# A change to a kernel

A Trainium2 kernel in raw Bass. Each change is traced through the code before it is run; then its result is given, and at the end why.

## The inputs

From the reference program:

~~~python
kernel_name = 'mk_gnn_ffn_d1_gnn_r16_3cc95a'
~~~

The reference program's inputs, by name, type and shape:

~~~text
x: float32 [625, 768]
src: int32 [10000]
dst: int32 [10000]
L0_gnn_W1: float32 [768, 768]
L0_gnn_b1: float32 [768]
L0_gnn_W2: float32 [768, 768]
L0_gnn_b2: float32 [768]
L0_ffn_ln1_g: float32 [768]
L0_ffn_ln1_b: float32 [768]
L0_ffn_ln2_g: float32 [768]
L0_ffn_ln2_b: float32 [768]
L0_ffn_Wq: float32 [12, 768, 64]
L0_ffn_Wk: float32 [12, 768, 64]
L0_ffn_Wv: float32 [12, 768, 64]
L0_ffn_Wp: float32 [768, 768]
L0_ffn_bp: float32 [768]
L0_ffn_Wg: float32 [768, 8]
L0_ffn_W1: float32 [8, 768, 3072]
L0_ffn_b1: float32 [8, 3072]
L0_ffn_W2: float32 [8, 3072, 768]
L0_ffn_b2: float32 [8, 768]
~~~

## The kernel

This version passes the check below. Parts that the changes do not touch are left out, as marked.

~~~python
from contextlib import ExitStack
import concourse.bass as bass
from concourse import mybir
F32 = mybir.dt.float32
F32R = mybir.dt.float32r
BF16 = mybir.dt.bfloat16
F16 = mybir.dt.float16
I32 = mybir.dt.int32
U32 = mybir.dt.uint32
ALU = mybir.AluOpType
ACT = mybir.ActivationFunctionType
AX = mybir.AxisListType.X
N, D = 625, 768
NE = 10000
H, HS = 12, 64
E, DF = 8, 3072
EPS = 1e-5
P = 125
C = N // P
HALF = 314
NP = 2 * HALF
DC = D // 128
HB = D // 2
PAIRS = H // 2
EC = NE // P
EU = 4
GROUPS = [8, 8, EC // EU - 16]
RADIX = 4096
CAP = 128
K_OVER = N // CAP
TILES = E + K_OVER
CH = 3 * D
FCH = DF // (CH // DC)
FW = CH // DC
JW = FW // 128
SCH = 2 * FCH
AHEAD = 3
SLOTS = 4
RAWS = 4
GNN1, GNN2, WQ, WK, WV, WP = range(6)
FRONT = 12
F_SLOTS, F_RAWS = 3, 2
def pairs(hi_lo_a, hi_lo_b):
    (ah, al), (bh, bl) = hi_lo_a, hi_lo_b
    return ((ah, bh), (ah, bl), (al, bh))
def build(nc, x, src, dst, gW1, gb1, gW2, gb2, ln1_g, ln1_b, ln2_g, ln2_b,
          Wq, Wk, Wv, Wp, bp, Wg, W1, b1, W2, b2, out):
    ctx = ExitStack()
    with ctx:
        def sb(name, shape, dt, stack=ctx):
            return stack.enter_context(nc.sbuf_tensor(name, shape, dt))
        def sem(name):
            return ctx.enter_context(nc.semaphore(name))
        def region(name, size, *variants):
            made = {}
            for variant in variants:
                with ExitStack() as s:
                    for n, shape, dt in variant:
                        made[n] = sb(n, shape, dt, s)
            sb(name, [128, size], F32)
            return made
        x1_d = nc.dram_tensor("x1_d", (N, D), F32, kind="Internal").ap()
        xf_d = nc.dram_tensor("xf_d", (N, D), F32, kind="Internal").ap()
        hs_d = nc.dram_tensor("hs_d", ((TILES + 1) * CAP, D), F32, kind="Internal").ap()
        ys_d = nc.dram_tensor("ys_d", ((TILES + 1) * CAP, D), F32, kind="Internal").ap()
        ident = sb("ident", [128, 128], F32)
        identb = sb("identb", [128, 128], BF16)
        cmask = sb("cmask", [P, 126], BF16)
        before = sb("before", [P, P], BF16)
        onesb = sb("onesb", [P, P], BF16)
        onesf = sb("onesf", [P, 1], F32)
        tri8 = sb("tri8", [P, E, E], F32)
        iota8 = sb("iota8", [P, E], F32)
        capk = sb("capk", [P, K_OVER], F32)
        lnT = sb("lnT", [128, 4 * DC], F32)
        rows = sb("rows", [4 * DC, 128], F32)
        b1T = sb("b1T", [128, E * DF // 128], F32)
        wg = sb("wg", [128, DC, E], F32)
        bc = [sb(f"bc{i}", [P, D], F32) for i in range(2)]
        stats = sb("stats", [P, 2, 6], F32)
        mv = sb("mv", [P, 2], F32)
        rstd = sb("rstd", [P, 1], F32)
        var = sb("var", [P, C], F32)
        root = sb("root", [P, C], F32)
        newt = sb("newt", [P, C], F32)
        dinv = sb("dinv", [P, C], F32)
        dtmp = sb("dtmp", [P, 2, C], F32)
# ... lines 88 to 98 left out
        wlo = [sb(f"wlo{i}", [128, CH], F32R) for i in range(F_SLOTS)]
        RB = 7680
        R0 = region("r0", RB + 512,
                    [("S", [P, C, NP], F32), ("ohs", [P, EU, 626], BF16), ("ohd", [P, EU, HALF], BF16),
                     ("zero", [128, D], F32)],
                    [("agh", [128, DC, NP], F32R), ("agl", [128, DC, NP], F32R)],
                    [("hTh", [128, DC, NP], F32R), ("hTl", [128, DC, NP], F32R)],
# ... lines 106 to 131 left out
        S, ohs, ohd = R0["S"], R0["ohs"], R0["ohd"]
# ... lines 133 to 136 left out
        xn = (R1["xnh"], R1["xnl"])
# ... lines 138 to 140 left out
        cint, clo, chi, ei, ef = (R2[n] for n in ("cint", "clo", "chi", "ei", "ef"))
        iota16 = R2["iota16"]
        Sd = (R2["Sh"], R2["Sl"])
        k_ = (R2["kh"], R2["kl"])
        x2, base = R2["x2"], R2["base"]
        xs, tmp, aff, b1r = R3["xs"], R3["tmp"], R3["aff"], R3["b1r"]
# ... lines 147 to 150 left out
        ps = ctx.enter_context(nc.psum_tensor("ps", [128, 8, 512], F32))
        def two(b, rows_=128):
            return ps[0:rows_, b:b + 2, 0:HALF]
        def wide(b, rows_):
            return ps[0:rows_, b:b + 2, 0:HB]
        def halves(t):
            return t.rearrange("p (a b) -> p a b", a=2)
        def blocks(b, rows_, n, width=128):
            flat = ps[0:rows_, b:b + 2, :].rearrange("p a b -> p (a b)")
            return flat[:, 0:n * 128].rearrange("p (n w) -> p n w", w=128)[:, :, 0:width]
        def turned_parts(u):
            c, nb = u % C, min(u % C + 1, 4)
            parts = [(blocks(4 + u % 2, P, nb, P), 0, nb)]
            if c == 4:
                parts.append((ps[0:P, 6:7, 384:384 + P], 4, 1))
            return parts
        def score_banks(u):
            h, c = divmod(u, C)
            return (c + 2 * (h % 2)) % 4
        def score_rows(u):
            b = score_banks(u)
            if u % C < 4:
                return ps[0:P, b, :]
            return ps[0:P, b:b + 2, :].rearrange("p a b -> p (a b)")
        UNITS = H * C
        s_edges, s_x, s_rows, s_b1r, s_wg, s_bc = (sem(n) for n in
                                                   ("edges_in", "x_in", "rows_in", "b1_in", "wg_in", "bias_in"))
# ... lines 178 to 180 left out
        s_const, s_pool = sem("consts_made"), sem("pool_steps")
        s_raw = [sem(f"raw_in{i}") for i in range(RAWS)]
        s_fhi, s_flo0, s_flo = sem("front_hi"), sem("front_lo_first"), sem("front_lo")
        s_var, s_root = sem("variances_made"), sem("roots_made")
        s_vec, s_act = sem("vector_steps"), sem("scalar_steps")
        s_ef, s_oh, s_ohused = sem("edge_columns"), sem("onehots_made"), sem("onehots_used")
        s_cnt, s_cint, s_cdec = sem("counts_done"), sem("counts_read"), sem("counts_decoded")
        s_S, s_deg, s_dinv, s_Shi, s_Slo = (sem(n) for n in ("adj_made", "deg_done", "dinv_made", "adj_hi", "adj_lo"))
        s_ln0, s_xnh, s_xnl, s_xb = (sem(n) for n in ("x_normed", "xn_hi", "xn_lo", "x_plus_b2"))
        s_misc, s_miscev = sem("vectors_turned"), sem("vectors_read")
        s_agg, s_aggh, s_aggl = sem("aggregated"), sem("agg_hi", ), sem("agg_lo")
        s_xw, s_t, s_hh, s_hl = sem("transformed"), sem("hidden_scaled"), sem("hidden_hi"), sem("hidden_lo")
        s_x1, s_xf, s_n1, s_xfb = sem("x1_made"), sem("xf_made"), sem("n1_made"), sem("xf_plus_bp")
        s_n1T, s_aff, s_hTh, s_hTl, s_pad = (sem(n) for n in ("n1_turned", "h_scaled", "hT_hi", "hT_lo", "hT_padded"))
        s_pj, s_pjh, s_pjl = sem("projected"), sem("projected_hi"), sem("projected_lo")
# ... lines 196 to 218 left out
        def wview(t):
            return t[:, :].rearrange("p (c f) -> p c f", c=3)
        class Count:
            def __init__(self, eng, s):
                self.eng, self.s, self.n = eng, s, 0
            def __call__(self, ins):
                self.n += 1
                ins.then_inc(self.s, 1)
                self.eng.wait_ge(self.s, self.n)
        def split(n):
            return (s_flo0, n) if n <= F_SLOTS else (s_flo, n - F_SLOTS)
        USED = {GNN1: (s_xw, C), GNN2: (s_xw, 2 * C), WQ: (s_pj, PAIRS), WK: (s_pj, 2 * PAIRS),
                WV: (s_pj, 2 * PAIRS + C), WP: (s_wp, C)}
        def raw_value(n):
            total = 0
            for m in range(n % F_RAWS, n + 1, F_RAWS):
                total += 48 if m // 2 in (WQ, WK, WV) else 16
            return total
        FULL = [raw_value(FRONT - 2), raw_value(FRONT - 1), 0, 0]
# ... lines 238 to 291 left out
        def _(g):
            step = Count(g, s_pool)
            gp = nc.gpsimd
            gp.iota(iota16[:, :], pattern=[[1, 626]], base=0, channel_multiplier=0,
                    allow_small_or_imprecise_dtypes=True).then_inc(s_const, 1)
            step(gp.memset(ident[:, :], 0.0))
            gp.affine_select(out=ident[:, :], in_=ident[:, :], compare_op=ALU.not_equal, fill=1.0,
                             base=0, pattern=[[-1, 128]], channel_multiplier=1).then_inc(s_const, 1)
            step(gp.memset(identb[:, :], 0.0))
            gp.affine_select(out=identb[:, :], in_=identb[:, :], compare_op=ALU.not_equal, fill=1.0,
                             base=0, pattern=[[-1, 128]], channel_multiplier=1).then_inc(s_const, 1)
            gp.memset(onesf[:, :], 1.0).then_inc(s_const, 1)
            for i, a in enumerate((gb1, gb2)):
                g.dma_start(bc[i][:, :], row(a).broadcast_to((P, D))).then_inc(s_bc, 16)
            gp.memset(onesb[:, :], 1.0).then_inc(s_const, 1)
            step(gp.memset(cmask[:, :], 0.0))
            gp.affine_select(out=cmask[:, :], in_=cmask[:, :], compare_op=ALU.is_ge, fill=-1e30,
                             base=0, pattern=[[-1, 126]], channel_multiplier=1).then_inc(s_const, 1)
            step(gp.memset(before[:, :], 1.0))
            gp.affine_select(out=before[:, :], in_=before[:, :], compare_op=ALU.is_gt, fill=0.0,
                             base=0, pattern=[[1, P]], channel_multiplier=-1).then_inc(s_const, 1)
            step(gp.memset(tri8[:, :, :], 1.0))
            gp.affine_select(out=tri8[:, :, :], in_=tri8[:, :, :], compare_op=ALU.is_ge, fill=0.0,
                             base=0, pattern=[[1, E], [-1, E]], channel_multiplier=0).then_inc(s_const, 1)
            gp.iota(iota8[:, :], pattern=[[1, E]], base=0, channel_multiplier=0,
                    allow_small_or_imprecise_dtypes=True).then_inc(s_const, 1)
            gp.iota(capk[:, :], pattern=[[CAP, K_OVER]], base=CAP, channel_multiplier=0,
                    allow_small_or_imprecise_dtypes=True).then_inc(s_const, 1)
            for n in range(F_SLOTS):
                g.wait_ge(s_fhi, n + 1)
                gp.tensor_tensor(wlo[n][:, :], raw[n % F_RAWS][:, :], whi[n][:, :], ALU.subtract).then_inc(s_flo0, 1)
            g.wait_ge(s_bc, 32)
            g.wait_ge(s_ln0, C)
            for c in range(C):
                gp.tensor_tensor(xs[:, c, :], xs[:, c, :], bc[1][:, :], ALU.add).then_inc(s_xb, 1)
            g.wait_ge(s_xb, C)
            g.dma_start(bc[1][:, :], row(bp).broadcast_to((P, D))).then_inc(s_bp, 16)
            g.wait_ge(s_bp, 16)
            for c in range(C):
                g.wait_ge(s_n1, c + 1)
                gp.tensor_tensor(xf[:, c, :], xf[:, c, :], bc[1][:, :], ALU.add).then_inc(s_xfb, 1)
            g.dma_start(tok(x1_d), xs[:, :, :]).then_inc(s_x1st, 16)
            g.wait_ge(s_xfb, C)
            g.dma_start(tok(xf_d), xf[:, :, :]).then_inc(s_xfst, 16)
# ... lines 336 to 357 left out
            def tile(t):
                g.wait_ge(s_hgT, t + 1)
                g.dma_start(hs[0:CAP, :], hs_d[bass.ds((t + 1) * CAP, CAP), :]).then_inc(s_hs, 16)
                g.wait_ge(s_yev, 2 * t + 2)
                g.dma_start(ys_d[bass.ds(t * CAP, CAP), :], ysb[0:CAP, :]).then_inc(s_yst, 16)
# ... lines 363 to 379 left out
        def _(a):
            act = nc.scalar
            def hi(out_, in_, s, func=ACT.Copy):
                act.activation(out_, in_, func).then_inc(s, 1)
            roots = [0]
            def root_of(n=1):
                roots[0] += 1
                a.wait_ge(s_var, roots[0])
                act.activation(root[:, 0:n], var[:, 0:n], ACT.Sqrt).then_inc(s_root, 1)
            def front(n):
                if n >= F_SLOTS:
                    a.wait_ge(*USED[(n - F_SLOTS) // 2])
                a.wait_ge(s_raw[n % F_RAWS], raw_value(n))
                hi(whi[n % F_SLOTS][:, :], raw[n % F_RAWS][:, :], s_fhi)
# ... lines 394 to 398 left out
            for g in range(len(GROUPS)):
                a.wait_ge(s_ohused, EU * sum(GROUPS[:g + 1]))
                if g:
                    a.wait_ge(s_cdec, g)
                act.activation(cint[:, :, :], ps[0:P, 0:C, 0:HALF], ACT.Copy).then_inc(s_cint, 1)
                if g == 0:
                    for c in range(C):
                        root_of()
                        a.wait_ge(s_ln0, c + 1)
                        hi(xn[0][:, c, :], tmp[:, c % 2, :], s_xnh)
                    for n in range(3):
                        front(n)
            a.wait_ge(s_misc, 1)
            act.activation(lnT[:, :], ps[:, 6, 0:4 * DC], ACT.Copy).then_inc(s_miscev, 1)
            act.activation(b1T[:, :], ps[:, 6, 128:320], ACT.Copy).then_inc(s_miscev, 1)
            root_of(C)
            a.wait_ge(s_dinv, 1)
            for c in range(C):
                act.activation(Sd[0][:, c, :], S[:, c, :], ACT.Copy, scale=dinv[:, c:c + 1]).then_inc(s_Shi, 1)
            def agg(r):
                for m in range(DC):
                    a.wait_ge(s_agg, r * DC + m + 1)
                    if not r and not m:
                        a.wait_ge(s_Slo, C)
                        a.wait_ge(s_zero, 16 * (TILES + 1 + K_OVER))
                    hi(halves(ag[0][:, m, :]), two(2 * (m % 2)), s_aggh)
            agg(0)
            for c in range(C):
                a.wait_ge(s_t, c + 1)
                hi(xn[0][:, c, :], tmp[:, c % 2, :], s_hh, ACT.Relu)
            front(3)
            front(4)
            agg(1)
            for _ in range(2 * C):
                root_of()
            for c in range(C):
# ... lines 435 to 437 left out
                for m in range(DC):
                    act.activation(aff[:, c % 2, m, :], blocks(2 * (c % 2), 128, DC, P)[:, m, :], ACT.Identity,
                                   scale=lnT[:, m:m + 1], bias=lnT[:, DC + m:DC + m + 1]).then_inc(s_aff, 1)
                a.wait_ge(s_aff, DC * (c + 1))
                hi(hT[0][:, :, c * P:(c + 1) * P], aff[:, c % 2, :, :], s_hTh)
# ... lines 443 to 445 left out
            def project_pairs(r):
                for m in range(PAIRS):
                    a.wait_ge(s_pj, r * PAIRS + m + 1)
                    if not r and not m:
                        a.wait_ge(s_xfst, 16)
                    hi(halves((q, k_)[r][0][:, m, :]), two(2 * (m % 2)), s_pjh)
# ... lines 452 to 463 left out
            def split_hi(n, t):
                if isinstance(t, int) and n < SLOTS:
                    a.wait_ge(*USED[WV if n == 0 else WP])
                else:
                    a.wait_ge(s_used, SCH * t + n + 1 - SLOTS)
                a.wait_ge(s_raw[n % RAWS], (SCH // RAWS * 16) * t + FULL[n % RAWS] + 16 * (n // RAWS + 1))
                hi(whi[n % SLOTS][:, :], raw[n % RAWS][:, :], s_mhi)
            def turned(u):
                h, c = divmod(u, C)
                a.wait_ge(s_tr, u + 1)
                if u == 0:
                    a.wait_ge(s_ptz, 1)
                elif c == 0 and h or c == 2 and h:
                    a.wait_ge(s_pv, 2 * h - 1 + c // 2)
                for place, b0, nb in turned_parts(u):
                    ins = act.activation(pT[0][:, b0:b0 + nb, c * P:(c + 1) * P], place, ACT.Copy)
                ins.then_inc(s_trh, 1)
            def head_out(h):
                r0 = 64 * (h % 2)
                a.wait_ge(s_pv, 2 * h + 2)
                hi(halves(q[0][r0:r0 + 64, h // 2, :]), ps[r0:r0 + 64, 6:8, 0:HALF], s_pvh)
# ... lines 485 to 498 left out
            def h2_turned(c):
                a.wait_ge(s_n2T, c + 1)
                for m in range(DC):
                    act.activation(h2T[:, m, c * P:(c + 1) * P], blocks(0, 128, DC, P)[:, m, :], ACT.Identity,
                                   scale=lnT[:, 2 * DC + m:2 * DC + m + 1],
                                   bias=lnT[:, 3 * DC + m:3 * DC + m + 1]).then_inc(s_h2T, 1)
# ... lines 505 to 514 left out
            def tile_in(n_in, n_a):
                a.wait_ge(s_hgT, n_in)
                for m in range(DC):
                    act.activation(hgf[:, m, :], blocks(6, 128, DC, CAP)[:, m, :], ACT.Identity,
                                   scale=lnT[:, 2 * DC + m:2 * DC + m + 1],
                                   bias=lnT[:, 3 * DC + m:3 * DC + m + 1]).then_inc(s_hga, 1)
                a.wait_ge(s_hga, n_a)
                hi(hg[0][:, :, :], hgf[:, :, :], s_hgh)
# ... lines 523 to 557 left out
        def _(d):
            dve = nc.vector
            step = Count(d, s_vec)
            def lo(out_, in_, hi_, s, relu=False):
                if relu:
                    dve.scalar_tensor_tensor(out_, in_, 0.0, hi_, ALU.max, ALU.subtract).then_inc(s, 1)
                else:
                    dve.tensor_tensor(out_, in_, hi_, ALU.subtract).then_inc(s, 1)
            def front(n):
                d.wait_ge(s_fhi, n + 1)
                lo(wlo[n % F_SLOTS][:, :], raw[n % F_RAWS][:, :], whi[n % F_SLOTS][:, :], s_flo)
            def rsqrt(in_, by, op, out_, n):
                rsqrts[0] += 1
                dve.tensor_scalar(var[:, 0:n], in_, by, None, op).then_inc(s_var, 1)
                d.wait_ge(s_root, rsqrts[0])
                step(dve.reciprocal(root[:, 0:n], root[:, 0:n]))
                step(dve.tensor_tensor(newt[:, 0:n], root[:, 0:n], root[:, 0:n], ALU.mult))
                step(dve.tensor_tensor(newt[:, 0:n], newt[:, 0:n], var[:, 0:n], ALU.mult))
                step(dve.tensor_scalar(newt[:, 0:n], newt[:, 0:n], -0.5, 1.5, ALU.mult, ALU.add))
                step(dve.tensor_tensor(out_, newt[:, 0:n], root[:, 0:n], ALU.mult))
            rsqrts = [0]
            def norm(out_, in_):
                dve.bn_stats(stats[:, 0, :], in_[:, 0:HB])
                step(dve.bn_stats(stats[:, 1, :], in_[:, HB:D]))
                step(dve.bn_aggr(mv[:, :], stats[:, :, :]))
                rsqrt(mv[:, 1:2], EPS, ALU.add, rstd[:, :], 1)
                return dve.tensor_scalar(out_, in_, mv[:, 0:1], rstd[:, :], ALU.subtract, ALU.mult)
            dve.memset(R0["zero"][:, :], 0.0).then_inc(s_zt, 1)
# ... lines 586 to 592 left out
            def onehots(i, first):
                for j in range(EU):
                    at = bass.ds(i * EU + j, 1)
                    if not first:
                        d.wait_ge(s_ohused, EU * i + j - (EU - 1))
                    dve.tensor_scalar(ohs[:, j, :], iota16[:, :], ef[:, 0, at], None, ALU.is_equal)
                    dve.tensor_scalar(ohd[:, j, :], iota16[:, 0:HALF], ef[:, 3, at], ef[:, 2, at],
                                      ALU.is_equal, ALU.mult).then_inc(s_oh, 1)
            def decode(g):
                d.wait_ge(s_cint, g + 1)
                dve.tensor_scalar(clo[:, :, :], cint[:, :, :], RADIX - 1, None, ALU.bitwise_and)
                step(dve.tensor_scalar(chi[:, :, :], cint[:, :, :], 12, None, ALU.logical_shift_right))
                dve.tensor_tensor(S[:, :, 0:HALF], S[:, :, 0:HALF], clo[:, :, :], ALU.add)
                dve.tensor_tensor(S[:, :, HALF:NP], S[:, :, HALF:NP], chi[:, :, :], ALU.add).then_inc(s_cdec, 1)
                d.wait_ge(s_cdec, g + 1)
            d.wait_ge(s_const, 10)
            at = 0
            for g, steps in enumerate(GROUPS):
                if g == 0:
                    onehots(0, True)
                    with d.Fori(1, steps) as i:
                        onehots(i, False)
                    d.wait_ge(s_x, 16)
                    for c in range(C):
                        if c >= 2:
                            d.wait_ge(s_xnl, c - 1)
                        norm(tmp[:, c % 2, :], xs[:, c, :]).then_inc(s_ln0, 1)
                        d.wait_ge(s_xnh, c + 1)
                        lo(xn[1][:, c, :], tmp[:, c % 2, :], xn[0][:, c, :], s_xnl)
                else:
                    with d.Fori(at, at + steps) as i:
                        onehots(i, False)
                at += steps
                decode(g)
            for c in range(C):
                last = dve.tensor_tensor(S[:, c, c * P:(c + 1) * P], S[:, c, c * P:(c + 1) * P],
                                         ident[0:P, 0:P], ALU.add).then_inc(s_S, 1)
            d.wait_ge(s_deg, 1)
            dve.tensor_scalar(dtmp[:, 0, :], ps[0:P, 5, 0:C], 0.0, None, ALU.is_gt)
            rsqrt(ps[0:P, 5, 0:C], 1.0, ALU.max, dtmp[:, 1, :], C)
            dve.tensor_tensor(dinv[:, :], dtmp[:, 0, :], dtmp[:, 1, :], ALU.mult).then_inc(s_dinv, 1)
            d.wait_ge(s_dinv, 1)
            for c in range(C):
                d.wait_ge(s_Shi, c + 1)
                dve.scalar_tensor_tensor(Sd[1][:, c, :], S[:, c, :], dinv[:, c:c + 1], Sd[0][:, c, :],
                                         ALU.mult, ALU.subtract).then_inc(s_Slo, 1)
            def agg(r):
                for m in range(DC):
                    d.wait_ge(s_aggh, r * DC + m + 1)
                    lo(halves(ag[1][:, m, :]), two(2 * (m % 2)), halves(ag[0][:, m, :]), s_aggl)
            agg(0)
            d.wait_ge(s_bc, 32)
            for c in range(C):
                d.wait_ge(s_xw, c + 1)
                if c >= 2:
                    d.wait_ge(s_hl, c - 1)
                dve.scalar_tensor_tensor(tmp[:, c % 2, :].rearrange("p (a b) -> p a b", a=2), wide(4 + 2 * (c % 2), P),
                                         dinv[:, c:c + 1], bc[0][:, :].rearrange("p (a b) -> p a b", a=2),
                                         ALU.mult, ALU.add).then_inc(s_t, 1)
                d.wait_ge(s_hh, c + 1)
                lo(xn[1][:, c, :], tmp[:, c % 2, :], xn[0][:, c, :], s_hl, relu=True)
            front(3)
            front(4)
            agg(1)
            d.wait_ge(s_xb, C)
            for c in range(C):
                d.wait_ge(s_xw, C + c + 1)
                dve.scalar_tensor_tensor(xs[:, c, :].rearrange("p (a b) -> p a b", a=2), wide(4 + 2 * (c % 2), P),
                                         dinv[:, c:c + 1], xs[:, c, :].rearrange("p (a b) -> p a b", a=2),
                                         ALU.mult, ALU.add).then_inc(s_x1, 1)
                d.wait_ge(s_x1, c + 1)
                norm(xf[:, c, :], xs[:, c, :]).then_inc(s_xf, 1)
                d.wait_ge(s_xf, c + 1)
                norm(n1[:, c, :], xf[:, c, :]).then_inc(s_n1, 1)
            for c in range(C):
                rows_ = slice(c * P, (c + 1) * P)
# ... lines 669 to 675 left out
            def project_pairs(r):
                for m in range(PAIRS):
                    d.wait_ge(s_pjh, r * PAIRS + m + 1)
                    lo(halves((q, k_)[r][1][:, m, :]), two(2 * (m % 2)), halves((q, k_)[r][0][:, m, :]), s_pjl)
# ... lines 680 to 696 left out
            def turned(u):
                c = u % C
                d.wait_ge(s_trh, u + 1)
                cols = slice(c * P, (c + 1) * P)
                for place, b0, nb in turned_parts(u):
                    ins = dve.tensor_tensor(pT[1][:, b0:b0 + nb, cols], place,
                                            pT[0][:, b0:b0 + nb, cols], ALU.subtract)
                ins.then_inc(s_trl, 1)
            def head_out(h):
                r0 = 64 * (h % 2)
                d.wait_ge(s_pvh, h + 1)
                lo(halves(q[1][r0:r0 + 64, h // 2, :]), ps[r0:r0 + 64, 6:8, 0:HALF],
                   halves(q[0][r0:r0 + 64, h // 2, :]), s_pvl)
# ... lines 710 to 732 left out
            def split_lo(n, t):
                d.wait_ge(s_mhi, SCH * t + n + 1)
                lo(wlo[n % SLOTS][:, :], raw[n % RAWS][:, :], whi[n % SLOTS][:, :], s_mlo)
# ... lines 736 to 814 left out
            def tile_in(n_h):
                d.wait_ge(s_hgh, n_h)
                lo(hg[1][:, :, :], hgf[:, :, :], hg[0][:, :, :], s_hgl)
# ... lines 818 to 863 left out
        def _(pe):
            mm = nc.tensor.matmul
            def wpart(n, c):
                i = (n + c // 3) % F_SLOTS
                return wview(whi[i])[:, c % 3, :], wview(wlo[i])[:, c % 3, :]
            def count(i, first, last):
                for j in range(EU):
                    pe.wait_ge(s_oh, EU * i + j + 1)
                    for m in range(C):
                        ins = mm(ps[0:P, m, 0:HALF], ohs[:, j, m * P:(m + 1) * P], ohd[:, j, :],
                                 start=first and j == 0, stop=last and j == EU - 1)
                    ins.then_inc(s_ohused, 1)
            at = 0
            for g, steps in enumerate(GROUPS):
                if g:
                    pe.wait_ge(s_cint, g)
                count(at, True, False)
                with pe.Fori(at + 1, at + steps - 1) as i:
                    count(i, False, False)
                count(at + steps - 1, False, True)
                at += steps
                if g == 0:
                    pe.wait_ge(s_const, 10)
                    pe.wait_ge(s_rows, 64)
                    pe.wait_ge(s_b1r, 32)
                    nc.tensor.transpose(ps[:, 6, 0:4 * DC], rows[:, :], ident[0:4 * DC, 0:4 * DC])
                    for i in range(2):
                        ins = nc.tensor.transpose(ps[:, 6, 128 + 96 * i:224 + 96 * i], b1r[:, i, :], ident[0:96, 0:96])
                    ins.then_inc(s_misc, 1)
            pe.wait_ge(s_S, C)
            for c2 in range(C):
                for c in range(C):
                    ins = mm(ps[0:P, 5, c2:c2 + 1], S[:, c, c2 * P:(c2 + 1) * P], onesf[:, :],
                             start=c == 0, stop=c == C - 1)
            ins.then_inc(s_deg, 1)
            def aggregate(r):
                for m in range(DC):
                    if r or m >= 2:
                        pe.wait_ge(s_aggl, r * DC + m - 1)
                    for half in range(2):
                        for c in range(C):
                            xp = [t[:, c, m * 128:(m + 1) * 128] for t in xn]
                            sp_ = [t[:, c, half * HALF:(half + 1) * HALF] for t in Sd]
                            for i, (l, rr) in enumerate(pairs(xp, sp_)):
                                ins = mm(ps[:, 2 * (m % 2) + half, 0:HALF], l, rr,
                                         start=c == 0 and i == 0, stop=c == C - 1 and i == 2)
                    ins.then_inc(s_agg, 1)
            def rows_product(lhs, n, c, bank):
                for half in range(2):
                    for m in range(DC):
                        lp = [t[:, m, c * P:(c + 1) * P] for t in lhs]
                        wp = [t[:, half * HB:(half + 1) * HB] for t in wpart(n, m)]
                        for i, (l, rr) in enumerate(pairs(lp, wp)):
                            ins = mm(ps[0:P, bank + half, 0:HB], l, rr,
                                     start=m == 0 and i == 0, stop=m == DC - 1 and i == 2)
                return ins
            pe.wait_ge(s_xnl, C)
            pe.wait_ge(s_Slo, C)
            pe.wait_ge(s_miscev, 2)
            aggregate(0)
            pe.wait_ge(s_aggl, DC)
            pe.wait_ge(*split(2))
            for c in range(C):
                if c >= 2:
                    pe.wait_ge(s_t, c - 1)
                ins = rows_product(ag, 2 * GNN1, c, 4 + 2 * (c % 2))
                ins.then_inc(s_xw, 1)
            pe.wait_ge(s_hl, C)
            aggregate(1)
            pe.wait_ge(s_aggl, 2 * DC)
            pe.wait_ge(*split(4))
            for c in range(C):
                pe.wait_ge(s_x1, c - 1) if c >= 2 else pe.wait_ge(s_t, C)
                rows_product(ag, 2 * GNN2, c, 4 + 2 * (c % 2)).then_inc(s_xw, 1)
            for c in range(C):
                pe.wait_ge(s_n1, c + 1)
# ... lines 940 to 966 left out
            def scores(u):
                h, c = divmod(u, C)
                r0, m = 64 * (h % 2), h // 2
                n = (c + 1) * P + (c + 1) % 2
                if u >= 3:
                    pe.wait_ge(s_ex, u - 2)
                b = score_banks(u)
                for a0, a1 in ((0, min(n, 512)), (512, n)):
                    if a1 <= a0:
                        continue
                    bank = b + a0 // 512
                    qp = [t[r0:r0 + 64, m, c * P:(c + 1) * P] for t in q]
                    kp = [t[r0:r0 + 64, m, a0:a1] for t in k_]
                    d0, d1 = max(c * P, a0), min(n, a1)
                    for i, (l, rr) in enumerate(pairs(qp, kp)):
                        ins = mm(ps[0:P, bank, 0:a1 - a0], l, rr, start=i == 0, stop=i == 2)
                        if i == 0 and d1 > d0:
                            mm(ps[0:P, bank, d0 - a0:d1 - a0], identb[0:P, 0:P], cmask[:, d0 - c * P:d1 - c * P],
                               start=False, stop=False)
                ins.then_inc(s_sc, 1)
            def turn(u):
                pe.wait_ge(s_nm, u + 1)
                if u >= 2:
                    pe.wait_ge(s_trl, u - 1)
                for place, b0, nb in turned_parts(u):
                    for b in range(nb):
                        ins = nc.tensor.transpose(place[:, b, :],
                                                  pr[:, u % 3, (b0 + b) * P:(b0 + b + 1) * P], ident[0:P, 0:P])
                ins.then_inc(s_tr, 1)
            def values(h, half):
                m = h // 2
                pe.wait_ge(s_trl, C * h + (C if half else 3))
                if h:
                    pe.wait_ge(s_pvl, h)
                parts = []
                for b in range(C):
                    t0 = max(b * P - b % 2, half * HALF)
                    t1 = (half + 1) * HALF
                    if t0 < t1:
                        vp = [t[:, b, m * 128:(m + 1) * 128] for t in v]
                        pp = [t[:, b, t0:t1] for t in pT]
                        parts += [(t0, l, rr) for l, rr in pairs(vp, pp)]
                parts = parts[0:2] + parts[3:] + parts[2:3]
                for i, (t0, l, rr) in enumerate(parts):
                    ins = mm(ps[:, 6 + half, t0 - half * HALF:HALF], l, rr, start=i == 0, stop=i == len(parts) - 1)
                ins.then_inc(s_pv, 1)
            def keep_busy(n):
                for _ in range(n):
                    mm(ps[:, 7, 0:512], k_[0][:, 0, 0:128], k_[0][:, 0, 0:512], start=True, stop=True)
            scores(0)
            for i in range(UNITS + 4):
                if i + 1 < UNITS:
                    scores(i + 1)
                    if i < 4:
                        keep_busy(4)
                if i >= 6 and (i - 6) % C == 0:
                    values((i - 6) // C, 0)
                if 2 <= i < UNITS + 2:
# ... lines 1025 to 1029 left out
            def turn_n2(c):
                pe.wait_ge(s_n2, c + 1)
                if c:
                    pe.wait_ge(s_h2T, DC * c)
                for m in range(DC):
                    ins = nc.tensor.transpose(blocks(0, 128, DC, P)[:, m, :], n2[:, c, m * 128:(m + 1) * 128],
                                              ident[0:P, 0:P])
                ins.then_inc(s_n2T, 1)
            def gate_products(c):
                pe.wait_ge(s_h2T, DC * (c + 1))
                for m in range(DC):
                    ins = mm(ps[0:P, 2, c * E:(c + 1) * E], h2T[:, m, c * P:(c + 1) * P], wg[:, m, :],
                             start=m == 0, stop=m == DC - 1)
                return ins
# ... lines 1044 to 1064 left out
            def tile_in(n_in, n_read):
                pe.wait_ge(s_hs, n_in)
                if n_read is not None:
                    pe.wait_ge(s_hgl, n_read)
                for m in range(DC):
                    ins = nc.tensor.transpose(blocks(6, 128, DC, CAP)[:, m, :], hs[0:CAP, m * 128:(m + 1) * 128],
                                              ident[0:CAP, 0:CAP])
                ins.then_inc(s_hgT, 1)
# ... lines 1073 to 1077 left out
                def turn_hid(k):
                    pe.wait_ge(s_hidev, FCH * t + k + 1)
                    if not first or k >= 2:
                        pe.wait_ge(s_bia, FCH * t + k - 1)
                    for j in range(JW):
                        ins = nc.tensor.transpose(blocks(2 + k % 2, 128, JW, CAP)[:, j, :],
                                                  hid[0:CAP, k % 2, j * 128:(j + 1) * 128], ident[0:CAP, 0:CAP])
                    ins.then_inc(s_hidT, 1)
# ... lines 1086 to 1122 left out
_INS = ["x", "src", "dst", "L0_gnn_W1", "L0_gnn_b1", "L0_gnn_W2", "L0_gnn_b2", "L0_ffn_ln1_g", "L0_ffn_ln1_b",
        "L0_ffn_ln2_g", "L0_ffn_ln2_b", "L0_ffn_Wq", "L0_ffn_Wk", "L0_ffn_Wv", "L0_ffn_Wp", "L0_ffn_bp",
        "L0_ffn_Wg", "L0_ffn_W1", "L0_ffn_b1", "L0_ffn_W2", "L0_ffn_b2"]
def kernel(**inputs):
# ... lines 1127 to 1132 left out
    for name in _INS:
        a = _np.ascontiguousarray(inputs[name])
        arrays[f"in_{name}"] = a
        args.append(nc.dram_tensor(f"in_{name}", a.shape, _mybir.dt.from_np(a.dtype), kind="ExternalInput").ap())
    out = nc.dram_tensor("out_x", (N, D), F32, kind="ExternalOutput").ap()
# ... lines 1138 to 1141 left out
~~~

## The check

Each version is built for the chip and then run in the instruction-level simulator with its race detector on. The run must end, and the outputs must be finite and agree with the reference within bounds. A version can fail by a data race, a semaphore race, a deadlock, NaN or inf, wrong values, a read of memory that it has not written, or a refusal by the build. The simulator fills memory that was never written with NaN and refuses most reads of bytes that still belong to an earlier tile.

## Change 1, to the kernel above

~~~diff
--- before.py
+++ after.py
@@ -22,6 +22,8 @@
 DC = D // 128
 HB = D // 2
 PAIRS = H // 2
+BIG = 4096
+DECODE_BUSY, DEG_BUSY = 40, 10
 EC = NE // P
 EU = 4
 GROUPS = [8, 8, EC // EU - 16]
@@ -68,7 +70,6 @@
         cmask = sb("cmask", [P, 126], BF16)
         before = sb("before", [P, P], BF16)
         onesb = sb("onesb", [P, P], BF16)
-        onesf = sb("onesf", [P, 1], F32)
         tri8 = sb("tri8", [P, E, E], F32)
         iota8 = sb("iota8", [P, E], F32)
         capk = sb("capk", [P, K_OVER], F32)
@@ -77,7 +78,12 @@
         b1T = sb("b1T", [128, E * DF // 128], F32)
         wg = sb("wg", [128, DC, E], F32)
         bc = [sb(f"bc{i}", [P, D], F32) for i in range(2)]
-        stats = sb("stats", [P, 2, 6], F32)
+        onesr = sb("onesr", [P, 2], F32R)
+        big = sb("big", [P, 2], BF16)
+        bigi = sb("bigi", [1, 2], I32)
+        stats = sb("stats", [P, C, 2, 6], F32)
+        mvx = sb("mvx", [P, C, 2], F32)
+        rx = sb("rx", [P, 2, C], F32)
         mv = sb("mv", [P, 2], F32)
         rstd = sb("rstd", [P, 1], F32)
         var = sb("var", [P, C], F32)
@@ -99,7 +105,7 @@
         wlo = [sb(f"wlo{i}", [128, CH], F32R) for i in range(F_SLOTS)]
         RB = 7680
         R0 = region("r0", RB + 512,
-                    [("S", [P, C, NP], F32), ("ohs", [P, EU, 626], BF16), ("ohd", [P, EU, HALF], BF16),
+                    [("S", [P, C, NP], I32), ("ohs", [P, EU, 626], BF16), ("ohd", [P, EU, HALF], BF16),
                      ("zero", [128, D], F32)],
                     [("agh", [128, DC, NP], F32R), ("agl", [128, DC, NP], F32R)],
                     [("hTh", [128, DC, NP], F32R), ("hTl", [128, DC, NP], F32R)],
@@ -184,12 +190,13 @@
         s_var, s_root = sem("variances_made"), sem("roots_made")
         s_vec, s_act = sem("vector_steps"), sem("scalar_steps")
         s_ef, s_oh, s_ohused = sem("edge_columns"), sem("onehots_made"), sem("onehots_used")
-        s_cnt, s_cint, s_cdec = sem("counts_done"), sem("counts_read"), sem("counts_decoded")
+        s_cint, s_cdec, s_cadd = sem("counts_read"), sem("counts_decoded"), sem("counts_added")
+        s_busy, s_big, s_bigs, s_bigi = (sem(n) for n in ("ones_made", "big_marked", "big_summed", "big_known"))
         s_S, s_deg, s_dinv, s_Shi, s_Slo = (sem(n) for n in ("adj_made", "deg_done", "dinv_made", "adj_hi", "adj_lo"))
         s_ln0, s_xnh, s_xnl, s_xb = (sem(n) for n in ("x_normed", "xn_hi", "xn_lo", "x_plus_b2"))
         s_misc, s_miscev = sem("vectors_turned"), sem("vectors_read")
         s_agg, s_aggh, s_aggl = sem("aggregated"), sem("agg_hi", ), sem("agg_lo")
-        s_xw, s_t, s_hh, s_hl = sem("transformed"), sem("hidden_scaled"), sem("hidden_hi"), sem("hidden_lo")
+        s_tb, s_xw, s_t, s_hh, s_hl = sem("hidden_biased"), sem("transformed"), sem("hidden_scaled"), sem("hidden_hi"), sem("hidden_lo")
         s_x1, s_xf, s_n1, s_xfb = sem("x1_made"), sem("xf_made"), sem("n1_made"), sem("xf_plus_bp")
         s_n1T, s_aff, s_hTh, s_hTl, s_pad = (sem(n) for n in ("n1_turned", "h_scaled", "hT_hi", "hT_lo", "hT_padded"))
         s_pj, s_pjh, s_pjl = sem("projected"), sem("projected_hi"), sem("projected_lo")
@@ -300,7 +307,6 @@
             step(gp.memset(identb[:, :], 0.0))
             gp.affine_select(out=identb[:, :], in_=identb[:, :], compare_op=ALU.not_equal, fill=1.0,
                              base=0, pattern=[[-1, 128]], channel_multiplier=1).then_inc(s_const, 1)
-            gp.memset(onesf[:, :], 1.0).then_inc(s_const, 1)
             for i, a in enumerate((gb1, gb2)):
                 g.dma_start(bc[i][:, :], row(a).broadcast_to((P, D))).then_inc(s_bc, 16)
             gp.memset(onesb[:, :], 1.0).then_inc(s_const, 1)
@@ -317,7 +323,13 @@
                     allow_small_or_imprecise_dtypes=True).then_inc(s_const, 1)
             gp.iota(capk[:, :], pattern=[[CAP, K_OVER]], base=CAP, channel_multiplier=0,
                     allow_small_or_imprecise_dtypes=True).then_inc(s_const, 1)
+            def add_counts(gr):
+                g.wait_ge(s_cdec, gr + 1)
+                gp.tensor_tensor(S[:, :, 0:HALF], S[:, :, 0:HALF], clo[:, :, :], ALU.add)
+                gp.tensor_tensor(S[:, :, HALF:NP], S[:, :, HALF:NP], chi[:, :, :], ALU.add).then_inc(s_cadd, 1)
             for n in range(F_SLOTS):
+                if n < len(GROUPS) - 1:
+                    add_counts(n)
                 g.wait_ge(s_fhi, n + 1)
                 gp.tensor_tensor(wlo[n][:, :], raw[n % F_RAWS][:, :], whi[n][:, :], ALU.subtract).then_inc(s_flo0, 1)
             g.wait_ge(s_bc, 32)
@@ -402,19 +414,21 @@
                     a.wait_ge(s_cdec, g)
                 act.activation(cint[:, :, :], ps[0:P, 0:C, 0:HALF], ACT.Copy).then_inc(s_cint, 1)
                 if g == 0:
-                    for c in range(C):
-                        root_of()
-                        a.wait_ge(s_ln0, c + 1)
-                        hi(xn[0][:, c, :], tmp[:, c % 2, :], s_xnh)
-                    for n in range(3):
-                        front(n)
-            a.wait_ge(s_misc, 1)
-            act.activation(lnT[:, :], ps[:, 6, 0:4 * DC], ACT.Copy).then_inc(s_miscev, 1)
-            act.activation(b1T[:, :], ps[:, 6, 128:320], ACT.Copy).then_inc(s_miscev, 1)
+                    front(0)
+                    a.wait_ge(s_misc, 1)
+                    act.activation(lnT[:, :], ps[:, 6, 0:4 * DC], ACT.Copy).then_inc(s_miscev, 1)
+                    act.activation(b1T[:, :], ps[:, 6, 128:320], ACT.Copy).then_inc(s_miscev, 1)
+                if g == 1:
+                    front(1)
+            for c in range(C):
+                a.wait_ge(s_S, C)
+                act.activation(Sd[0][:, c, :], S[:, c, :], ACT.Copy).then_inc(s_Shi, 1)
             root_of(C)
-            a.wait_ge(s_dinv, 1)
-            for c in range(C):
-                act.activation(Sd[0][:, c, :], S[:, c, :], ACT.Copy, scale=dinv[:, c:c + 1]).then_inc(s_Shi, 1)
+            root_of(C)
+            for c in range(C):
+                a.wait_ge(s_ln0, c + 1)
+                hi(xn[0][:, c, :], tmp[:, c % 2, :], s_xnh)
+            front(2)
             def agg(r):
                 for m in range(DC):
                     a.wait_ge(s_agg, r * DC + m + 1)
@@ -425,7 +439,7 @@
             agg(0)
             for c in range(C):
                 a.wait_ge(s_t, c + 1)
-                hi(xn[0][:, c, :], tmp[:, c % 2, :], s_hh, ACT.Relu)
+                hi(xn[0][:, c, :], tmp[:, c % 2, :], s_hh)
             front(3)
             front(4)
             agg(1)
@@ -577,9 +591,9 @@
                 step(dve.tensor_tensor(out_, newt[:, 0:n], root[:, 0:n], ALU.mult))
             rsqrts = [0]
             def norm(out_, in_):
-                dve.bn_stats(stats[:, 0, :], in_[:, 0:HB])
-                step(dve.bn_stats(stats[:, 1, :], in_[:, HB:D]))
-                step(dve.bn_aggr(mv[:, :], stats[:, :, :]))
+                dve.bn_stats(stats[:, 0, 0, :], in_[:, 0:HB])
+                step(dve.bn_stats(stats[:, 0, 1, :], in_[:, HB:D]))
+                step(dve.bn_aggr(mv[:, :], stats[:, 0, :, :]))
                 rsqrt(mv[:, 1:2], EPS, ALU.add, rstd[:, :], 1)
                 return dve.tensor_scalar(out_, in_, mv[:, 0:1], rstd[:, :], ALU.subtract, ALU.mult)
             dve.memset(R0["zero"][:, :], 0.0).then_inc(s_zt, 1)
@@ -600,42 +614,62 @@
                                       ALU.is_equal, ALU.mult).then_inc(s_oh, 1)
             def decode(g):
                 d.wait_ge(s_cint, g + 1)
+                if g:
+                    d.wait_ge(s_cadd, g)
                 dve.tensor_scalar(clo[:, :, :], cint[:, :, :], RADIX - 1, None, ALU.bitwise_and)
-                step(dve.tensor_scalar(chi[:, :, :], cint[:, :, :], 12, None, ALU.logical_shift_right))
-                dve.tensor_tensor(S[:, :, 0:HALF], S[:, :, 0:HALF], clo[:, :, :], ALU.add)
-                dve.tensor_tensor(S[:, :, HALF:NP], S[:, :, HALF:NP], chi[:, :, :], ALU.add).then_inc(s_cdec, 1)
-                d.wait_ge(s_cdec, g + 1)
-            d.wait_ge(s_const, 10)
+                dve.tensor_scalar(chi[:, :, :], cint[:, :, :], 12, None, ALU.logical_shift_right).then_inc(s_cdec, 1)
+            d.wait_ge(s_const, 9)
+            dve.tensor_copy(onesr[:, :], onesb[:, 0:2]).then_inc(s_busy, 1)
             at = 0
             for g, steps in enumerate(GROUPS):
                 if g == 0:
                     onehots(0, True)
                     with d.Fori(1, steps) as i:
                         onehots(i, False)
-                    d.wait_ge(s_x, 16)
-                    for c in range(C):
-                        if c >= 2:
-                            d.wait_ge(s_xnl, c - 1)
-                        norm(tmp[:, c % 2, :], xs[:, c, :]).then_inc(s_ln0, 1)
-                        d.wait_ge(s_xnh, c + 1)
-                        lo(xn[1][:, c, :], tmp[:, c % 2, :], xn[0][:, c, :], s_xnl)
                 else:
                     with d.Fori(at, at + steps) as i:
                         onehots(i, False)
                 at += steps
                 decode(g)
-            for c in range(C):
-                last = dve.tensor_tensor(S[:, c, c * P:(c + 1) * P], S[:, c, c * P:(c + 1) * P],
-                                         ident[0:P, 0:P], ALU.add).then_inc(s_S, 1)
+            d.wait_ge(s_cdec, len(GROUPS))
+            dve.tensor_tensor(S[:, :, 0:HALF], S[:, :, 0:HALF], clo[:, :, :], ALU.add)
+            step(dve.tensor_tensor(S[:, :, HALF:NP], S[:, :, HALF:NP], chi[:, :, :], ALU.add))
+            for c in range(C):
+                dve.tensor_tensor(S[:, c, c * P:(c + 1) * P], S[:, c, c * P:(c + 1) * P],
+                                  ident[0:P, 0:P], ALU.add).then_inc(s_S, 1)
+            for c in range(C):
+                d.wait_ge(s_Shi, c + 1)
+                lo(Sd[1][:, c, :], S[:, c, :], Sd[0][:, c, :], s_Slo)
+            d.wait_ge(s_x, 16)
+            for c in range(C):
+                for i in range(2):
+                    ins = dve.bn_stats(stats[:, c, i, :], xs[:, c, i * HB:(i + 1) * HB])
+            step(ins)
+            for c in range(C):
+                ins = dve.bn_aggr(mvx[:, c, :], stats[:, c, :, :])
+            step(ins)
+            rsqrt(mvx[:, :, 1], EPS, ALU.add, rx[:, 0, :], C)
             d.wait_ge(s_deg, 1)
-            dve.tensor_scalar(dtmp[:, 0, :], ps[0:P, 5, 0:C], 0.0, None, ALU.is_gt)
-            rsqrt(ps[0:P, 5, 0:C], 1.0, ALU.max, dtmp[:, 1, :], C)
-            dve.tensor_tensor(dinv[:, :], dtmp[:, 0, :], dtmp[:, 1, :], ALU.mult).then_inc(s_dinv, 1)
+            deg = ps[0:P, 5, 0:2 * C].rearrange("p (c o) -> p c o", o=2)[:, :, 0]
+            dve.tensor_scalar(dtmp[:, 0, :], deg, 0.0, None, ALU.is_gt)
+            rsqrt(deg, 1.0, ALU.max, dtmp[:, 1, :], C)
+            step(dve.tensor_tensor(dinv[:, :], dtmp[:, 0, :], dtmp[:, 1, :], ALU.mult))
+            dve.tensor_tensor(rx[:, 1, :], rx[:, 0, :], dinv[:, :], ALU.mult).then_inc(s_dinv, 1)
+            step(dve.reduce_max(mv[:, 0:1], deg, AX))
+            dve.tensor_scalar(big[:, 0:1], mv[:, 0:1], float(BIG), None, ALU.is_ge).then_inc(s_big, 1)
             d.wait_ge(s_dinv, 1)
-            for c in range(C):
-                d.wait_ge(s_Shi, c + 1)
-                dve.scalar_tensor_tensor(Sd[1][:, c, :], S[:, c, :], dinv[:, c:c + 1], Sd[0][:, c, :],
-                                         ALU.mult, ALU.subtract).then_inc(s_Slo, 1)
+            for c in range(C + 1):
+                if 2 <= c < C:
+                    d.wait_ge(s_xnl, c - 1)
+                if c < C:
+                    dve.tensor_scalar(tmp[:, c % 2, :], xs[:, c, :], mvx[:, c, 0:1], rx[:, 1, c:c + 1],
+                                      ALU.subtract, ALU.mult).then_inc(s_ln0, 1)
+                if c:
+                    d.wait_ge(s_xnh, c)
+                    lo(xn[1][:, c - 1, :], tmp[:, (c - 1) % 2, :], xn[0][:, c - 1, :], s_xnl)
+                if c == 1:
+                    d.wait_ge(s_bigs, 1)
+                    dve.tensor_copy(bigi[0:1, 0:1], ps[0:1, 4, 0:1]).then_inc(s_bigi, 1)
             def agg(r):
                 for m in range(DC):
                     d.wait_ge(s_aggh, r * DC + m + 1)
@@ -648,9 +682,12 @@
                     d.wait_ge(s_hl, c - 1)
                 dve.scalar_tensor_tensor(tmp[:, c % 2, :].rearrange("p (a b) -> p a b", a=2), wide(4 + 2 * (c % 2), P),
                                          dinv[:, c:c + 1], bc[0][:, :].rearrange("p (a b) -> p a b", a=2),
-                                         ALU.mult, ALU.add).then_inc(s_t, 1)
+                                         ALU.mult, ALU.add).then_inc(s_tb, 1)
+                d.wait_ge(s_tb, c + 1)
+                dve.tensor_scalar(tmp[:, c % 2, :], tmp[:, c % 2, :], 0.0, dinv[:, c:c + 1], ALU.max, ALU.mult
+                                  ).then_inc(s_t, 1)
                 d.wait_ge(s_hh, c + 1)
-                lo(xn[1][:, c, :], tmp[:, c % 2, :], xn[0][:, c, :], s_hl, relu=True)
+                lo(xn[1][:, c, :], tmp[:, c % 2, :], xn[0][:, c, :], s_hl)
             front(3)
             front(4)
             agg(1)
@@ -883,31 +920,52 @@
                 count(at + steps - 1, False, True)
                 at += steps
                 if g == 0:
-                    pe.wait_ge(s_const, 10)
+                    pe.wait_ge(s_const, 9)
                     pe.wait_ge(s_rows, 64)
                     pe.wait_ge(s_b1r, 32)
                     nc.tensor.transpose(ps[:, 6, 0:4 * DC], rows[:, :], ident[0:4 * DC, 0:4 * DC])
                     for i in range(2):
                         ins = nc.tensor.transpose(ps[:, 6, 128 + 96 * i:224 + 96 * i], b1r[:, i, :], ident[0:96, 0:96])
                     ins.then_inc(s_misc, 1)
-            pe.wait_ge(s_S, C)
+            def keep_busy(n, left, right):
+                for _ in range(n):
+                    mm(ps[0:left.shape[-1], 7, 0:512], left, right, start=True, stop=True)
+            keep_busy(DECODE_BUSY, onesb[:, :], ohs[:, 0, 0:512])
+            pe.wait_ge(s_busy, 1)
+            pe.wait_ge(s_Shi, C)
+            pe.wait_ge(s_Slo, C)
             for c2 in range(C):
                 for c in range(C):
-                    ins = mm(ps[0:P, 5, c2:c2 + 1], S[:, c, c2 * P:(c2 + 1) * P], onesf[:, :],
-                             start=c == 0, stop=c == C - 1)
+                    for i, t in enumerate(Sd):
+                        ins = mm(ps[0:P, 5, 2 * c2:2 * c2 + 2], t[:, c, c2 * P:(c2 + 1) * P], onesr[:, :],
+                                 start=c == 0 and i == 0, stop=c == C - 1 and i == 1)
             ins.then_inc(s_deg, 1)
-            def aggregate(r):
+            keep_busy(DEG_BUSY, onesb[:, :], ohs[:, 0, 0:512])
+            pe.wait_ge(s_big, 1)
+            mm(ps[0:1, 4, 0:2], big[:, 0:1], onesb[:, 0:2], start=True, stop=True).then_inc(s_bigs, 1)
+            keep_busy(DEG_BUSY, onesb[:, :], ohs[:, 0, 0:512])
+            pe.wait_ge(s_bigi, 1)
+            any_big = pe.value_load(bigi[0:1, 0:1], min_val=0, max_val=P)
+            def aggregate(r, exact):
                 for m in range(DC):
                     if r or m >= 2:
                         pe.wait_ge(s_aggl, r * DC + m - 1)
                     for half in range(2):
                         for c in range(C):
+                            if not r and not m and not half:
+                                pe.wait_ge(s_xnl, c + 1)
                             xp = [t[:, c, m * 128:(m + 1) * 128] for t in xn]
                             sp_ = [t[:, c, half * HALF:(half + 1) * HALF] for t in Sd]
-                            for i, (l, rr) in enumerate(pairs(xp, sp_)):
-                                ins = mm(ps[:, 2 * (m % 2) + half, 0:HALF], l, rr,
-                                         start=c == 0 and i == 0, stop=c == C - 1 and i == 2)
+                            products = pairs(sp_, xp)[0:2 if exact else 3]
+                            for i, (rr, l) in enumerate(products):
+                                ins = mm(ps[:, 2 * (m % 2) + half, 0:HALF], l, rr, start=c == 0 and i == 0,
+                                         stop=c == C - 1 and i == len(products) - 1)
                     ins.then_inc(s_agg, 1)
+            def aggregation(r):
+                with pe.If(any_big > 0):
+                    aggregate(r, False)
+                with pe.If(any_big < 1):
+                    aggregate(r, True)
             def rows_product(lhs, n, c, bank):
                 for half in range(2):
                     for m in range(DC):
@@ -917,10 +975,8 @@
                             ins = mm(ps[0:P, bank + half, 0:HB], l, rr,
                                      start=m == 0 and i == 0, stop=m == DC - 1 and i == 2)
                 return ins
-            pe.wait_ge(s_xnl, C)
-            pe.wait_ge(s_Slo, C)
             pe.wait_ge(s_miscev, 2)
-            aggregate(0)
+            aggregation(0)
             pe.wait_ge(s_aggl, DC)
             pe.wait_ge(*split(2))
             for c in range(C):
@@ -929,7 +985,7 @@
                 ins = rows_product(ag, 2 * GNN1, c, 4 + 2 * (c % 2))
                 ins.then_inc(s_xw, 1)
             pe.wait_ge(s_hl, C)
-            aggregate(1)
+            aggregation(1)
             pe.wait_ge(s_aggl, 2 * DC)
             pe.wait_ge(*split(4))
             for c in range(C):
@@ -1010,15 +1066,12 @@
                 for i, (t0, l, rr) in enumerate(parts):
                     ins = mm(ps[:, 6 + half, t0 - half * HALF:HALF], l, rr, start=i == 0, stop=i == len(parts) - 1)
                 ins.then_inc(s_pv, 1)
-            def keep_busy(n):
-                for _ in range(n):
-                    mm(ps[:, 7, 0:512], k_[0][:, 0, 0:128], k_[0][:, 0, 0:512], start=True, stop=True)
             scores(0)
             for i in range(UNITS + 4):
                 if i + 1 < UNITS:
                     scores(i + 1)
                     if i < 4:
-                        keep_busy(4)
+                        keep_busy(4, k_[0][:, 0, 0:128], k_[0][:, 0, 0:512])
                 if i >= 6 and (i - 6) % C == 0:
                     values((i - 6) // C, 0)
                 if 2 <= i < UNITS + 2:
~~~

### Trace

1. Inventory, in diff order.
- Constants: BIG, DECODE_BUSY and DEG_BUSY are new.
- SBUF: onesf goes. onesr, big, bigi, mvx and rx come, and stats grows to [P,C,2,6]. S becomes I32.
- Semaphores: s_cnt goes. s_cadd, s_busy, s_big, s_bigs, s_bigi and s_tb come.
- GpSimd: one s_const increment is removed, and add_counts runs before the first two wlo splits.
- ACT: miscev copies move into g==0, front(0) stays there, and front(1) goes into g==1. Sd[0] is a plain copy of S. Two root_of(C) calls precede the xn[0] copies and front(2).
- DVE: decode shortens, the final add is separate, and the norm of x is batched with dinv folded in. A big flag is made, and the hidden layer gets a second multiply.
- PE: busy matmuls use bank 7, deg uses bank 5 in column pairs, the flag uses bank 4, and two If branches wrap aggregate.

2. s_const. The remaining increments are iota16, ident, identb, onesb, cmask, before, tri8, iota8 and capk: nine. Both printed waits now say 9, so they still mean all constants. Any wait in the omitted lines cannot be checked.

3. Counts, trip g=0. ACT waits s_ohused 32, copies banks 0-4 to cint, and raises s_cint to 1. DVE makes clo and chi, and chi raises s_cdec to 1. VectorE is FIFO, so clo precedes that increment. GpSimd waits s_cdec 1, adds both halves, and raises s_cadd to 1. Could DVE overwrite clo too early at g=1? `d.wait_ge(s_cadd, g)` holds it at 1. Could ACT overwrite cint too early? `a.wait_ge(s_cdec, g)` still follows both reads.

4. Trips g=1 and g=2. GpSimd's second add needs s_cdec 2, which itself followed s_cadd 1, so its S accumulation is ordered with the first. At g=2, DVE waits s_cadd 2, decodes, waits s_cdec 3 and adds into S itself. GpSimd's range stops at n=1 because len(GROUPS)-1 is 2, so exactly one engine adds each group. Each core adds only its own partitions, so the Trainium skill's cross-core warning in "GPSIMD Engine Reference" does not bite.

5. Is there a cycle among the new waits? GpSimd order is add 0, wlo 0 (s_fhi 1), add 1, wlo 1 (s_fhi 2), wlo 2 (s_fhi 3). ACT does front(0) right after cint 0, then s_misc, cint 1, front(1), cint 2. PE raises s_misc before its g=1 wait on s_cint 1. DVE decode(2) needs add 1, which needs only wlo 0 and s_cdec 2. Front(2) comes later, and nothing before it needs s_flo0 3. The chain advances, assuming the omitted loader fills raw 0 and 1 freely.

6. S to Sd. DVE's final add is under step. Identity blocks raise s_S to 5. ACT waits s_S 5 before every Sd[0] write, so cint, clo, chi, ef and iota16 in R2 are dead by then even if they share bytes. DVE's lo waits s_Shi c+1. ACT reads int32 and writes F32R; the subtract mixes I32 and F32R, both converted to fp32 in the datapath. Values stay below 2^24, so they are exact.

7. Root pairs. Through n1, DVE makes two rsqrt calls of width C, then 2C from norm: 12. For these, ACT does root_of(C) twice, then `for _ in range(2 * C)`: 12. The order also matches, since both wide roots precede the s_ln0 waits.

8. deg. PE waits s_busy, s_Shi 5 and s_Slo 5. Each c2 group opens once and closes after ten matmuls, so clearing bank 5's bits between groups keeps finished data. Columns 0,2,4,6,8 are read after s_deg. onesr is written from onesb before s_busy. Sh plus Sl restores S.

9. Busy matmuls. onesb and ohs[:,0,0:512] are both written: PE has waited for every s_oh value. ACT overwrites the R0 bytes only after s_agg, raised by later PE matmuls in order. Bank 7 has no reader then; ACT's lnT and b1T reads are in bank 6. No collision arises.

10. Flag. mv gets max deg under step; big column 0 is written and only column 0 is read. The bank 4 write follows s_Shi, hence ACT's final count read. DVE copies into bigi after s_bigs; PE loads after s_bigi. Does this deadlock? DVE reaches s_bigs at c=1, after s_big. PE needs no s_xnl before s_bigi. It advances. The value is at most 125, inside the declared bounds. Whether `pe.value_load` is accepted is builder behaviour; the printed form gives an integer SBUF cell with a completed write.

11. Branches. Conditions >0 and <1 are complementary, and each branch has the same waits and six s_agg increments. The False branch issues (Sh,xh),(Sh,xl),(Sl,xh). The other drops Sl·xh, allowed because every entry is at most its column degree, under 4096. Stop indices follow len(products). Operand order `(rr, l)` matches pairs(sp_, xp).

12. Algebra. Formerly source-side dinv sat in Sd. Now layer one has rx[:,1] = rstd·dinv, and layer two has max(.,0)·dinv. Destination dinv remains in both wide() reads. The in-place second step waits s_tb, and PE's bank release waits s_t, later than the bank read. lo drops relu because tmp is already clipped.

13. x loop. c=0 writes tmp[0]. c=1 writes tmp[1], then lo(0) after s_xnh 1. c=2 waits s_xnl 1 before reusing tmp[0]. c=5 only does lo(4). PE waits s_xnl c+1 on first touch of each c, covering both xn parts. GpSimd changes xs only after s_ln0 5.

14. wlo[2]: is it ready for GNN2? PE waits s_aggl 2 * DC and split(4) = (s_flo, 1) before it, and the wlo[2] link to PE runs through the omitted loader lines. The change delays front(2) but removes no printed wait on this path; the omitted part is not guessed at.

15. Space. Growth is a few hundred bytes per partition; the total cannot be formed. Semaphores grow by five net; the total is likewise not visible.

16. Weighing: no printed fault was found. The riskiest new access is GpSimd's read of clo/chi and update of S beside DVE, closed by `d.wait_ge(s_cadd, g)` together with `g.wait_ge(s_cdec, gr + 1)`. Residual risk lies in the PE register load and branches, and in the delayed wlo[2]. The forecast is a pass.

Verdict before the run: it passes the check (chance of passing: 80 in 100).

### Result

The version passed the check.

## Why change 1 passed

A near version failed with a data race:

~~~text
RaceCondition: Single-core race (core 0)
WRITE(tmp) without proper synchronization with prior op READ(tmp) which is DVE instruction #221, but this WRITE is only synchronized with DVE instructions through #219.
Prior Instruction I-2171 : DVE TensorTensor wait:S[xn_hi]>=1 out=[dt.float32r@xnl_set:[[3840, 125], [1, 768]]] in=[dt.float32@tmp_set:[[1536, 125], [1, 768]], dt.float32r@xnh_set:[[3840, 125], [1, 768]]] op=AluOpType.subtract  update:S[xn_lo]++1
[cut]
~~~

From that version to this one:

~~~diff
--- before.py
+++ after.py
@@ -660,4 +660,6 @@
             d.wait_ge(s_dinv, 1)
             for c in range(C + 1):
+                if 2 <= c < C:
+                    d.wait_ge(s_xnl, c - 1)
                 if c < C:
                     dve.tensor_scalar(tmp[:, c % 2, :], xs[:, c, :], mvx[:, c, 0:1], rx[:, 1, c:c + 1],
~~~

The place that could most easily have broken is the reuse of the two `tmp` halves in the new loop `for c in range(C + 1):`. The old loop had `if c >= 2:` with `d.wait_ge(s_xnl, c - 1)`, and the change removes that loop. The new one needs its own guard, `if 2 <= c < C:` with `d.wait_ge(s_xnl, c - 1)`.

At c=0 `tmp[:, 0, :]` is written. At c=1 `tmp[:, 1, :]` is written, then `lo` reads `tmp[:, 0, :]` and raises `s_xnl` to 1. At c=2 the wait for 1 holds until that read is complete, and only then is half 0 rewritten. The waits at c=3 and c=4 are for 2 and 3. At c=5 neither half of `tmp` is written.

The near version lacks exactly these two lines. Its message names the read, DVE #221, a subtract that waits `xn_hi` >= 1 and raises `xn_lo`, so it is the first `lo`. The writer's id is not printed; it is likely the `tensor_scalar` at c=2. The writer is synchronized only through #219, likely the c=0 write, known complete through the `s_xnh` wait.

The rule comes from the message: queue order on VectorE does not order a compute instruction's write after an earlier one's read; a wait on completion or an explicit drain must. The Trainium skill's "VectorE: DVE Perf Modes" measures read-after-write hazards, not this write-after-read, so the near version's effect on a chip is open (not run).

The trace in hindsight. The forecast was right. Step 13 decided it: it ran c=0, 1, 2 and 5 and found `s_xnl` 1 before half 0 of `tmp` is reused, the very order whose loss the near run reports. Step 16 ranked the `clo`/`chi` handoff as riskiest; that closure is sound too.



The pass settles, for the simulator, step 10's doubt about `pe.value_load` and the delayed `wlo[2]` of step 14, which rested on left-out loader lines. Steps 5 and 15 also leaned on unseen loader lines and totals. The pass does not say which branch of `aggregation` ran.

To carry over. When a double-buffered loop is rewritten as a skewed one on a single VectorE queue, check that each rewrite of a half still comes after a wait that proves the last read of that half complete, or an explicit drain, since the race detector does not take queue order for it.
